# A change to a kernel

A Trainium2 kernel in raw Bass. Each change is traced through the code before it is run; then its result is given, and at the end why.

## The inputs

From the reference program:

~~~python
kernel_name = 'mk_cond_resid_d1_seqx_r4_586c96'
~~~

The reference program's inputs, by name, type and shape:

~~~text
x: float32 [128, 64, 1024]
cond_512: float32 [128, 128]
L0_cond_weights: float32 [4, 64, 64, 3]
L0_cond_biases: float32 [4, 64]
L0_cond_mod_w: float32 [4, 64, 128]
L0_cond_mod_b: float32 [4, 64]
~~~

## The kernel

This version passes the check below. Parts that the changes do not touch are left out, as marked.

~~~python
from contextlib import ExitStack
import concourse.bass as bass
from concourse import mybir
ALU = mybir.AluOpType
ACT = mybir.ActivationFunctionType
F32 = mybir.dt.float32
F32R = mybir.dt.float32r
B = 128
C = 64
NG = 4
NGR = B // NG
NC = NG * C
Q = 2
NQ = B // Q
H = 256
XW = H + 2
EC = 32
XR = 3
XH = 3
TR = 2
YR = 2
NP = 4
NX = 9
JUNK = 12
EPS = 1e-8 * (C * 9)
PROLOGUE = [(0, 0), (0, 1), (0, 2), (0, 3), (0, 4), (0, 5), (0, 6), (1, 0), (1, 1)]
FIRST = [[(1, 2), (1, 3)], [(1, 4), (1, 5), (1, 6)], [(2, 0), (2, 1)], [(2, 2), (2, 3), (3, 0), (3, 1)]]
SLOTS = [[(1, 4), (1, 5), (1, 6)], [(2, 2)], [(2, 3)], [(3, 0), (3, 1)]]
S0, W0, W1, S2, W2, W3, W4 = range(7)
PARTS = [slice(S0, W1 + 1), slice(S2, W3 + 1)]
XO, XE0, XO1 = range(3)
def units_of(b):
    g, i = divmod(b, NG)
    return [(g + d, u) for d, u in (SLOTS if g else FIRST)[i] if g + d < NGR]
ORDER = PROLOGUE + [x for b in range(B) for x in units_of(b)]
PLACE = {x: n for n, x in enumerate(ORDER)}
def build(nc, xin, xe, cw, a2, b1, q3, ed, wt2, wt, m2, m301, eye, out, oute):
    with ExitStack() as ctx:
        def sb(name, shape, dt=F32):
            return ctx.enter_context(nc.sbuf_tensor(name, shape, dt))
        def sem(name):
            return ctx.enter_context(nc.semaphore(name))
        X = sb("X", [128, XR, Q, 4, XW])
        xh = sb("xh", [128, XH, Q, 3, XW], F32R)
        xl = sb("xl", [128, XH, Q, 3, XW], F32R)
        T = sb("T", [128, TR, Q, 2, H])
        Wf = sb("Wf", [128, 2, 7, 128])
        W = sb("W", [128, 2, 7, 2, 2, 2, 128], F32R)
        M = sb("M", [128, 2, 2, 128], F32R)
# ... lines 50 to 56 left out
        ID = sb("ID", [128, 2, 128])
# ... lines 58 to 66 left out
        E = sb("E", [128, 4, 3, 128])
        MS = sb("MS", [128, 2 * 128 + 8])
        EYE = sb("EYE", [128, 128])
        S = sb("S", [128, 4, B])
        DD = sb("DD", [128, 4, B])
        RR = sb("RR", [128, 4, B])
# ... lines 73 to 82 left out
        XE = sb("XE", [128, B, 8])
        EP = sb("EP", [128, B, 3])
        ZE = sb("ZE", [128, EC, 7])
        Y = sb("Y", [128, EC, 12])
        U = sb("U", [128, EC, 10])
        HH = sb("HH", [128, EC, 10])
# ... lines 89 to 93 left out
        WT = Tw[0:64, 0:768].rearrange("p (l t m) -> p l t m", l=4, t=3)
        A2f = Tw[:, 768:1280]
        Cf = Tw[:, 1280:1792].rearrange("p (d m) -> p d m", d=4)
        SQ = X[0:64, XR - 1].rearrange("p q e k -> p (q e k)")[:, 0:1536].rearrange("p (l t m) -> p l t m", l=4, t=3)
        M301 = flat3(Wf, 0, 384)
        eyes = [EYE[:]] + [flat3(Wf, a, a + 128) for a in (384, 512, 640)]
        ST = MS[:, 128:256]
        BB = MS[:, 256:264].rearrange("p (k l) -> p k l", k=2)
        b1w = flat(b1s, 0, 4 * C).rearrange("p (s c) -> p s c", s=4)
        B1hw, B1lw = (t[:].rearrange("p a v b -> p (a v b)") for t in (B1h, B1l))
        XS = flat(b1s, 0, 8 * EC).rearrange("p (b n) -> p b n", n=8)
        XB = flat(b1s, 8 * EC, 15 * EC).rearrange("p (b n) -> p b n", n=7)
        Y2 = flat(RR, 0, 10 * EC).rearrange("p (b n) -> p b n", n=10)
        def psum(name):
            return ctx.enter_context(nc.psum_tensor(name, [128, 512], F32))
        pg = [psum(f"pg{i}") for i in range(NP)]
        pe_ = psum("pe")
        py = [psum(f"py{i}") for i in range(YR)]
        ps = psum("ps")
        pm = ps[:, 0:H]
        RP = pe_[:, 128:512].rearrange("p (l b) -> p l b", l=3)
        kp = pe_[0:64, 128:256]
        scales = {2: pg[3][:, 0:128], 3: pg[2][:, 0:128], 0: ps[:, 0:128], 1: ps[:, 128:256]}
        s_in = {n: sem("i_" + n) for n in ("m2", "m301", "wt2", "wt", "q3", "a2", "cw", "b1", "ed", "xe", "eye")}
        s_x = [sem(f"x{i}") for i in range(XR)]
        s_st = [sem(f"st{i}") for i in range(TR)]
        s_w = [sem("w0"), sem("w1")]
        s_w0, s_w1 = sem("w00"), sem("w01")
        s_h0, s_l0, s_sa = sem("h0"), sem("l0"), sem("sa")
        s_xh, s_xl = sem("xh"), sem("xl")
        s_s, s_cd = sem("s"), sem("cd")
        s_a, s_ae, s_p, s_y, s_eo = (sem(n) for n in ("a", "ae", "p", "y", "eo"))
        s_c, s_ce = sem("c"), sem("ce")
        s_q3f, s_q3h, s_q3l = sem("q3f"), sem("q3h"), sem("q3l")
        s_q2h, s_q2l, s_gh, s_gl, s_wh, s_wl = (sem(n) for n in ("q2h", "q2l", "gh", "gl", "wh", "wl"))
        s_id = sem("id")
        s_e, s_ed = sem("e"), sem("ed")
        s_a2, s_cl, s_b1d = sem("a2l"), sem("cl"), sem("b1d")
        s_pp, s_ch, s_eps, s_ms, s_sq, s_ss, s_rr, s_sc, s_k0, s_b1, s_j, s_ey, s_vh, s_vl, s_k = (
            sem(n) for n in ("pp", "ch", "eps", "ms", "sq", "ss", "rr", "sc", "k0", "b1", "j", "ey", "vh", "vl", "k"))
        PP_S2, PP_E2, PP_S3, PP_S01, PP_B1, PP_E, PP_K1, PP_K2, PP_K3 = range(1, 10)
        SC_S3, SC_D32, SC_D21, SC_D, SC_K2, SC_K3, SC_CV = range(1, 8)
        K_A2, K_B1, K_C, K_K1 = 1, 2, 3, 4
        AT = {2: 0, 0: 1, 1: 2, 3: 3}
        L = {0: 0, 1: 1, 3: 2, 2: 3}
        r32 = lambda ap: ap.bitcast(F32)
        def bc(ap, n):
            return ap.unsqueeze(2).to_broadcast([ap.shape[0], ap.shape[1], n])
        def bc2(ap, n):
            return ap.rearrange("p (a b) -> p a b", a=2).unsqueeze(2).to_broadcast([ap.shape[0], 2, n * C, 2])
        def split_mm(eng, o, wh_, wl_, rh, rl, first, last, onto=False):
            eng.matmul(o, wh_, rh, start=first, stop=False, skip_group_check=onto)
            eng.matmul(o, wh_, rl, start=False, stop=False, skip_group_check=onto)
            return eng.matmul(o, wl_, rh, start=False, stop=last, skip_group_check=onto)
        def lone_mm(eng, o, wh_, wl_, r, first, last):
            eng.matmul(o, wh_, r, start=first, stop=False)
            return eng.matmul(o, wl_, r, start=False, stop=last)
        def lone_low(eng, h, f):
            return eng.tensor_tensor(h, f, r32(h), ALU.subtract)
        gs = lambda ap, g: ap[:, g * NG:(g + 1) * NG]
        bank = lambda ap, v: ap[:, 0:256 * v].rearrange("p (a v m) -> p a v m", a=2, v=v)
        cols = lambda ap: ap.rearrange("p a (m b) -> p a m b", b=2) if len(ap.shape) == 3 else ap.rearrange(
            "p a v (m b) -> p a (v m) b", b=2)
        cnt = lambda g, u: PLACE[g, u] + 1
        q3b = lambda: q3s[:].rearrange("p v o -> p (v o)").unsqueeze(2).to_broadcast([128, 2 * C, 2])
        q3d = lambda g, a: D32[:, g * NG + 2 * a:g * NG + 2 * a + 2].unsqueeze(1).to_broadcast([128, 2 * C, 2])
        taps_of = lambda g, t, k: W[:, g % 2, PARTS[k], t, :, 0].rearrange("p v a m -> p a v m")
        lo, hi = slice(0, 64), slice(64, 128)
        crossed = lambda g: 16 * (NX * (g // 2 + 1) - (3 if g == NGR - 1 else 0))
        block = ctx.enter_context(nc.Block())
        @block.sync
        def _(sp):
            for n, dst, src in (("m2", MS[:], m2),
                                ("m301", M301, m301),
                                ("q3", q3s[:], q3.rearrange("p (k o) -> p k o", k=2)),
                                ("b1", b1w, b1.rearrange("p (s c) -> p s c", s=4)),
                                ("a2", A2f, a2)):
                sp.dma_start(dst, src).then_inc(s_in[n], 16)
            def load(n):
                if n == XR - 1:
                    sp.wait_ge(s_pp, PP_E)
                if n >= XR:
                    sp.wait_ge(s_xl, n - XR + 1)
                sp.dma_start(X[:, n % XR, :, 0:2], xin[n * Q:(n + 1) * Q].rearrange("b p e k -> p b e k")
                             ).then_inc(s_x[n % XR], 16)
            def store(n):
                sp.wait_ge(s_y, Q * (n + 1))
                sp.dma_start(out[n * Q:(n + 1) * Q].rearrange("b p e k -> p b e k"), T[:, n % TR]
                             ).then_inc(s_st[n % TR], 16)
            def cross(g, k):
                w = r32(W[:, g % 2])
                sp.wait_ge(s_wh, 3 * g + k + 1)
                sp.wait_ge(s_wl, 3 * g + k + 1)
                a = slice(0 if g else 1, 2)
                if k == 0:
                    sp.dma_start(w[hi, S0:W1 + 1, :, a, 1], w[lo, S0:W1 + 1, :, a, 0]).then_inc(s_w[g % 2], 16)
                    sp.dma_start(w[lo, S0, :, a, 1], w[hi, W0, :, a, 0]).then_inc(s_w[g % 2], 16)
                    sp.dma_start(w[lo, W1, :, a, 1], w[hi, W0, :, a, 0]).then_inc(s_w[g % 2], 16)
                elif k == 1:
                    sp.dma_start(w[hi, S2:W3 + 1, :, a, 1], w[lo, S2:W3 + 1, :, a, 0]).then_inc(s_w[g % 2], 16)
                    sp.dma_start(w[lo, W2, :, a, 1], w[hi, W1, :, a, 0]).then_inc(s_w[g % 2], 16)
                    sp.dma_start(w[lo, W3:W4 + 1, :, a, 1], w[hi, W2:W3 + 1, :, a, 0]).then_inc(s_w[g % 2], 16)
                else:
                    sp.dma_start(w[lo, W4, :, a, 0], r32(M[lo, :, a])).then_inc(s_w[g % 2], 16)
                    sp.dma_start(w[hi, W4, :, a, 1], r32(M[lo, :, a])).then_inc(s_w[g % 2], 16)
                    sp.dma_start(w[lo, S2, :, a, 1], r32(M[hi, :, a])).then_inc(s_w[g % 2], 16)
            load(0)
            for n, dst, src in (("cw", Cf, cw.rearrange("p (d m) -> p d m", d=4)),
                                ("ed", E[:], ed.rearrange("p (l t m) -> p l t m", l=4, t=3))):
                sp.dma_start(dst, src).then_inc(s_in[n], 16)
            sp.wait_ge(s_k0, K_B1)
            for p in (lo, hi):
                sp.dma_start(r32(B1dh[p, :]), r32(B1hw[lo, 2 * C:11 * C])).then_inc(s_b1d, 16)
            sp.wait_ge(s_b1, 1)
            for p in (lo, hi):
                sp.dma_start(r32(B1dl[p, :]), r32(B1lw[lo, 2 * C:11 * C])).then_inc(s_b1d, 16)
            load(1)
            load(2)
            sp.dma_start(XE[:], xe).then_inc(s_in["xe"], 16)
            w = r32(W[:, 0])
            sp.wait_ge(s_h0, 1)
            sp.wait_ge(s_l0, 1)
            sp.dma_start(w[hi, S0:W1 + 1, :, 0, 1], w[lo, S0:W1 + 1, :, 0, 0]).then_inc(s_w0, 16)
            sp.dma_start(w[lo, S0, :, 0, 1], w[hi, W0, :, 0, 0]).then_inc(s_w0, 16)
            sp.dma_start(w[lo, W1, :, 0, 1], w[hi, W0, :, 0, 0]).then_inc(s_w1, 16)
            for k in range(3):
                cross(0, k)
# ... lines 221 to 243 left out
            for i in range(TR):
                sp.wait_ge(s_st[i], 16 * (len(range(i, NQ, TR)) + (Q - 1 if i == n % TR else 0)))
            sp.wait_ge(s_eo, 16)
        @block.tensor
        def _(pe):
            def taps(b, o, e, js, onto=False):
                g, i = divmod(b, NG)
                n, q = divmod(b, Q)
                for k, (j, start, stop) in enumerate(js):
                    w = [W[:, g % 2, j, t, i // 2].rearrange("p r (o b) -> p (r o) b", b=2)[:, :, i % 2]
                         for t in range(2)]
                    m = split_mm(pe, o, w[0], w[1], xh[:, n % XH, q, e, k:k + H], xl[:, n % XH, q, e, k:k + H], start, stop, onto)
                return m
            def conv_shared(b):
                g, i = divmod(b, NG)
                n, q = divmod(b, Q)
                if b == 0:
                    pe.wait_ge(s_h0, 2)
                    pe.wait_ge(s_l0, 2)
                    pe.wait_ge(s_w0, 16 * 2)
                    pe.wait_ge(s_vh, 2)
                    pe.wait_ge(s_vl, 2)
                elif i == 0 or b == Q:
                    pe.wait_ge(s_wh, 3 * g + 2)
                    pe.wait_ge(s_wl, 3 * g + 2)
                    pe.wait_ge(s_w[g % 2], crossed(g))
                if b == B - NG:
                    pe.wait_ge(s_vh, 3)
                    pe.wait_ge(s_vl, 3)
                if q == 0:
                    pe.wait_ge(s_xh, n + 1)
                    pe.wait_ge(s_xl, n + 1)
                if b:
                    pe.wait_ge(s_ae, b)
                taps(b, pm, XO, ((S0, True, False), (S2, False, False), (W4, False, True))).then_inc(s_a, 1)
            def conv_rest(b):
                pe.wait_ge(s_ae, b + 1)
                if b == 0:
                    pe.wait_ge(s_w1, 16)
                o = py[b % YR]
                taps(b, o[:, H:2 * H], XO1, ((W1, False, False), (W3, False, True)), True)
                taps(b, o[:, 0:H], XE0, ((W0, False, False), (W2, False, False), (W4, False, True)), True).then_inc(s_p, 1)
            def unit(g, u):
                n = PLACE[g, u]
                o = [bank(pg[n % NP], 1)[:, :, 0]] if u in (1, 6) else [bank(pg[n % NP], 2)[:, :, v] for v in range(2)]
                if n >= NP:
# ... lines 290 to 294 left out
                    else:
                        pe.wait_ge(s_ce, n - NP + 1)
                def a_(p, d):
                    return [t[:, 256 * p + 128 * d:256 * p + 128 * d + 128] for t in (A2h, A2l)]
                def b_(o, v, p, first, last):
                    if p < 2:
                        w = [t[:, 2 * v - p + 1].rearrange("p r i -> p (r i)") for t in (B1h, B1l)]
                        return split_mm(pe, o, *w, Q2h[:, :, p], Q2l[:, :, p], first, last)
                    w = [t[:, (0, 4 * C, 7 * C)[v - 1]:(2 * C, 6 * C, 9 * C)[v - 1]] for t in (B1dh, B1dl)]
                    return lone_mm(pe, o, *w, Q2h[:, :, 2], first, last)
                def c_(o, v, p, first, last):
                    d = v - p
                    if p < 3:
                        return split_mm(pe, o, Ch[:, d, :], Cl[:, d, :], Gh[:, :, p], Gl[:, :, p], first, last)
                    return lone_mm(pe, o, Ch[:, 2 + d, :], Cl[:, 2 + d, :], Gh[:, :, 3], first, last)
# ... lines 310 to 344 left out
                elif u == 5:
# ... lines 346 to 350 left out
                    m = c_(o[1], 3, 3, False, True)
                else:
                    m = c_(o[0], 4, 3, True, True)
                m.then_inc(s_c, 1)
            def edge(c, k):
                pe.wait_ge(s_ed, 5 * c + k + 1)
# ... lines 357 to 363 left out
                elif k == 2:
                    for t in range(3):
                        m = pe.matmul(pe_[:, 0:8 * EC], E[:, 2, t, :], U[:, :, t:t + 8], start=t == 0, stop=t == 2)
                else:
                    for t in range(3):
                        m = pe.matmul(pe_[:, 0:3 * EC], E[:, 3, t, :], XB[:, :, t:t + 5:2], start=t == 0, stop=t == 2)
# ... lines 370 to 373 left out
            def scale(l, w):
                return pe.matmul(scales[l], w, ST, start=True, stop=True)
            def energy(o, l):
                for t in range(3):
                    m = pe.matmul(o, SQ[:, AT[l], t], tmp[0:64, L[l], :], start=t == 0, stop=t == 2)
                return m
            pe.wait_ge(s_in["m2"], 16)
            scale(2, MS[:, 0:128]).then_inc(s_pp, 1)
# ... lines 382 to 399 left out
            for l in (0, 1, 3):
                m = energy(py[1][:, L[l] * 128:L[l] * 128 + 128], l)
            m.then_inc(s_pp, 1)
            pe.wait_ge(s_b1, 1)
            for x in PROLOGUE[2:4]:
                unit(*x)
            def constant(w, l):
                for t in range(3):
                    m = pe.matmul(pe_[0:64, 0:128], w(t), tmp[0:64, l, :], start=t == 0, stop=t == 2)
                m.then_inc(s_pp, 1)
            pe.wait_ge(s_in["ed"], 16)
            pe.wait_ge(s_k0, K_K1)
            constant(lambda t: E[0:64, 1, t, 0:64], 0)
            pe.wait_ge(s_cl, 1)
            for x in PROLOGUE[4:7]:
                unit(*x)
            for x in PROLOGUE[7:]:
                unit(*x)
            for i in range(JUNK):
                pe.matmul(py[i % YR][:, :], A2h[:, 0:128], A2h[:, :], start=True, stop=True)
            conv_shared(0)
            pe.wait_ge(s_sc, SC_K2)
            constant(lambda t: WT[:, AT[2], t], 3)
            conv_shared(1)
            for x in FIRST[0]:
                unit(*x)
            pe.wait_ge(s_sc, SC_K3)
            constant(lambda t: WT[:, AT[3], t], 2)
            conv_rest(0)
            for x in FIRST[1]:
                unit(*x)
            conv_rest(1)
            conv_shared(2)
            for x in FIRST[2]:
                unit(*x)
            conv_rest(2)
            conv_shared(3)
            for x in FIRST[3]:
                unit(*x)
            edge(0, 0)
            for b in range(NG, B):
                g, i = divmod(b, NG)
                for x in units_of(b):
                    unit(*x)
                late = b + 1 < B and units_of(b + 1)
                if not late:
                    conv_shared(b)
                conv_rest(b - 1)
                if late:
# ... lines 449 to 453 left out
        def _(act):
# ... lines 455 to 457 left out
            def x_high(n):
                act.wait_ge(s_x[n % XR], 16 * (n // XR + 1))
                act.wait_ge(s_s, n + 1)
                if n >= XH:
                    act.wait_ge(s_p, Q * (n - XH + 1))
                act.copy(xh[:, n % XH], X[:, n % XR, :, 1:4]).then_inc(s_xh, 1)
            def shared_copy(b):
                act.wait_ge(s_a, b + 1)
                if b >= YR:
                    act.wait_ge(s_y, b - YR + 1)
                act.copy(py[b % YR][:, :].rearrange("p (e k) -> p e k", e=2),
                         pm.unsqueeze(1).to_broadcast([128, 2, H])).then_inc(s_ae, 1)
            def result(b):
                n, q = divmod(b, Q)
                act.wait_ge(s_p, b + 1)
                if q == 0 and n >= TR:
                    act.wait_ge(s_st[n % TR], 16 * (n // TR))
                act.activation(T[:, n % TR, q].rearrange("p e k -> p (e k)"), py[b % YR][:, :], ACT.Identity,
                               bias=cv[:, b:b + 1], scale=DD[:, L[3], b:b + 1]).then_inc(s_y, 1)
            def q3_full(g):
                act.wait_ge(s_q3h, g)
                act.wait_ge(s_q3l, 2 * g)
                for i in range(NG):
                    m = act.mul(Q3f[:, i // 2].rearrange("p v (o b) -> p v o b", b=2)[:, :, :, i % 2], q3s[:],
                                D32[:, g * NG + i:g * NG + i + 1])
                m.then_inc(s_q3f, 1)
            def q3_high(g):
                act.wait_ge(s_q3f, g + 1)
                if g:
                    act.wait_ge(s_c, cnt(g - 1, 1))
                act.copy(Q3h[:], Q3f[:]).then_inc(s_q3h, 1)
            def high(g, u):
                act.wait_ge(s_ce, cnt(g, u))
                k = 1 if u == 1 else 2
                src = bank(pg[PLACE[g, u] % NP], k)
                if u < 2:
                    if g:
                        act.wait_ge(s_c, cnt(g - 1, 3))
                    act.copy(Q2h[:, :, 2 * u:2 * u + k], src).then_inc(s_q2h, 1)
                else:
                    if g:
                        act.wait_ge(s_c, cnt(g - 1, 6))
                    act.copy(Gh[:, :, 2 * u - 4:2 * u - 2], src).then_inc(s_gh, 1)
            def w_high(g, k):
                if k < 2:
                    act.wait_ge(s_cd, 2 * g + k + 1)
                    if g >= 2:
                        act.wait_ge(s_p, NG * (g - 1))
                    act.copy(taps_of(g, 0, k), Wf[:, :, PARTS[k]]).then_inc(s_wh, 1)
                else:
                    act.wait_ge(s_ce, cnt(g, 6))
                    if g:
                        act.wait_ge(s_w[(g - 1) % 2], crossed(g - 1))
                    act.copy(M[:, 0], Wf[:, :, W4]).then_inc(s_wh, 1)
            def pair_high(a, k):
                s_ = (s_wh if a else s_h0)
                if k < 2:
                    act.wait_ge(s_cd, k + 1)
                    act.copy(W[:, 0, PARTS[k], 0, a, 0], Wf[:, a, PARTS[k]]).then_inc(s_, 1)
                else:
                    act.wait_ge(s_ce, cnt(0, 6))
                    act.copy(M[:, 0, a], Wf[:, a, W4]).then_inc(s_, 1)
            def square(a, e):
                return act.activation(SQ[:, a:e].rearrange("p l t (d m) -> p (l t) d m", d=2),
                                      WT[:, a:e].rearrange("p l t m -> p (l t) m").unsqueeze(2).to_broadcast(
                                          [64, 3 * (e - a), 2, C]), ACT.Square).then_inc(s_sq, 1)
            def root(r, e):
                return act.activation(r, e, ACT.Abs_reciprocal_sqrt, bias=eps[:, 0:1]).then_inc(s_rr, 1)
            act.wait_ge(s_eps, 1)
            act.activation(RR[:, 0, 0:1], eps[:], ACT.Abs_reciprocal_sqrt)
            act.wait_ge(s_in["wt2"], 16)
            square(0, 1)
            act.wait_ge(s_in["m2"], 16)
            act.wait_ge(s_pp, PP_S2)
            act.activation(tmp[0:64, L[2]], scales[2][0:64], ACT.Square, bias=BB[0:64, 1, 2:3]).then_inc(s_ss, 1)
            act.wait_ge(s_in["wt"], 16)
            square(1, 4)
            act.wait_ge(s_pp, PP_E2)
            root(RR[:, L[2]], pe_[:, 0:128])
            act.wait_ge(s_in["a2"], 16)
            act.copy(A2h[:], A2f).then_inc(s_k0, 1)
            act.wait_ge(s_in["q3"], 16)
            act.wait_ge(s_sc, SC_D32)
            for i in range(NG):
                m = act.mul(Q3h[:, i // 2].rearrange("p v (o b) -> p v o b", b=2)[:, :, :, i % 2], q3s[:], D32[:, i:i + 1])
            m.then_inc(s_q3h, 1)
            act.wait_ge(s_pp, PP_S01)
            for l in (2, 1):
                act.activation(S[:, l], scales[l], ACT.Identity, bias=BB[:, 1, l:l + 1]).then_inc(s_sa, 1)
            act.activation(tmp[0:64, L[3]], S[0:64, 3], ACT.Square)
            for l in (0, 1):
# ... lines 549 to 552 left out
            act.copy(B1hw[:, C:11 * C].rearrange("p (m h c) -> p m h c", m=5, h=2),
                     py[0][:, 0:5 * C].rearrange("p (m c) -> p m c", m=5).unsqueeze(2).to_broadcast([128, 5, 2, C])).then_inc(s_k0, 1)
            act.wait_ge(s_in["cw"], 16)
            act.copy(Ch[:], Cf).then_inc(s_k0, 1)
            high(0, 0)
            high(0, 1)
            act.wait_ge(s_pp, PP_E)
            root(RR[:, 0:3], py[1][:, 0:384].rearrange("p (l b) -> p l b", l=3))
            act.activation(S[:, 0], scales[0], ACT.Identity, bias=BB[:, 1, 0:1]).then_inc(s_sa, 1)
            x_high(0)
            act.wait_ge(s_k, 1)
            act.mul(tmp[:, 0], DD[:, L[1]], BB[:, 0, 0:1]).then_inc(s_k0, 1)
            high(0, 2)
            q3_high(1)
            high(0, 3)
            pair_high(0, 0)
            act.copy(W[lo, 0, W2, 0, 0, 1], Wf[hi, 0, W1])
            pair_high(0, 1)
            pair_high(0, 2)
            act.copy(W[hi, 0, S2:W3 + 1, 0, 0, 1], Wf[lo, 0, S2:W3 + 1])
            m = act.copy(W[lo, 0, W3:W4 + 1, 0, 0, 1], Wf[hi, 0, W2:W3 + 1])
            m.then_inc(s_vh, 1)
            for p, d, r, q in ((lo, W4, 0, lo), (hi, W4, 1, lo), (lo, S2, 1, hi)):
                m = act.copy(W[p, 0, d, 0, 0, r], Wf[q, 0, W4])
            m.then_inc(s_vh, 1)
            for k in range(3):
                pair_high(1, k)
            high(1, 0)
            shared_copy(0)
            high(1, 1)
            shared_copy(1)
            x_high(1)
            high(1, 2)
            high(1, 3)
            q3_high(2)
            act.wait_ge(s_sc, SC_CV)
            result(0)
            w_high(1, 0)
            result(1)
            shared_copy(2)
            w_high(1, 1)
            w_high(1, 2)
            high(2, 0)
            high(2, 1)
            q3_full(3)
            q3_high(3)
            shared_copy(3)
            x_high(2)
            high(2, 2)
            high(2, 3)
            high(3, 0)
            high(3, 1)
            q3_full(4)
            for b in range(NG, B):
                g, i = divmod(b, NG)
# ... lines 608 to 621 left out
                for x in units_of(b):
                    if x[1] == 4:
                        w_high(x[0], 1)
                        w_high(x[0], 2)
                        if last:
                            for p, d, r, q in ((lo, W4, 0, lo), (hi, W4, 1, lo), (lo, S2, 1, hi)):
                                m = act.copy(W[p, (g + 1) % 2, d, 0, :, r], Wf[q, :, W4])
                            m.then_inc(s_vh, 1)
                if i == 1 and g + 3 < NGR:
# ... lines 631 to 636 left out
        def _(pool):
# ... lines 638 to 642 left out
            for d in range(2):
                pool.memset(r32(W[lo, d, W0, :, :, 1]), 0.0)
            for r in range(XR - 1):
                pool.memset(X[:, r, :, 3, XW - 1:XW], 0.0)
            pool.wait_ge(s_in["eye"], 16)
            for k, e in ((6.0, 1), (15.0, 2), (20.0, 3)):
                m = pool.tensor_scalar(eyes[e], EYE[:], k, None, ALU.mult)
            m.then_inc(s_ey, 1)
            for t in (ZE, Y, U, HH):
                m = pool.memset(t[:], 0.0)
            m.then_inc(s_ms, 1)
            pool.wait_ge(s_ms, 2)
            def q3_full(g):
                if g:
                    pool.wait_ge(s_q3h, g)
                    pool.wait_ge(s_q3l, 2 * g)
                for a in range(2):
                    m = pool.tensor_tensor(Q3f[:, a].rearrange("p v (o b) -> p (v o) b", b=2), q3b(), q3d(g, a), ALU.mult)
                m.then_inc(s_q3f, 1)
            def q3_low(g):
                pool.wait_ge(s_q3h, g + 1)
                pool.tensor_tensor(Q3l[:], Q3f[:, :, 0], r32(Q3h[:, :, 0]), ALU.subtract).then_inc(s_q3l, 1)
                pool.wait_ge(s_q3l, 2 * g + 1)
                lone_low(pool, Q3h[hi, :, 1], Q3f[hi, :, 1]).then_inc(s_q3l, 1)
                pool.wait_ge(s_q3l, 2 * g + 2)
            def identity(g):
                if g:
                    pool.wait_ge(s_ce, cnt(g - 1, 5))
                pool.tensor_tensor(cols(ID[:]), EYE[:, 0:C].unsqueeze(1).unsqueeze(3).to_broadcast([128, 2, C, 2]),
                                   bc2(gs(inv3, g), 1), ALU.mult).then_inc(s_id, 1)
            def columns(n):
                pool.wait_ge(s_x[n % XR], 16 * (n // XR + 1))
                if n == XR - 1:
                    pool.memset(X[:, n, :, 3, XW - 1:XW], 0.0)
                x = X[:, n % XR]
                pool.tensor_tensor(x[:, :, 3, 0:XW - 1], x[:, :, 0, 1:XW], x[:, :, 1, 0:XW - 1], ALU.subtract)
                pool.tensor_tensor(x[:, :, 2], x[:, :, 0], x[:, :, 1], ALU.subtract).then_inc(s_s, 1)
            def x_low(n):
                pool.wait_ge(s_xh, n + 1)
                pool.tensor_tensor(xl[:, n % XH], X[:, n % XR, :, 1:4], r32(xh[:, n % XH]), ALU.subtract).then_inc(s_xl, 1)
            pool.wait_ge(s_sc, SC_D21)
            columns(0)
            pool.wait_ge(s_k0, K_C)
            pool.tensor_tensor(Cl[:], Cf, r32(Ch[:]), ALU.subtract).then_inc(s_cl, 1)
            q3_full(1)
            pool.wait_ge(s_k, 1)
            x_low(0)
            pool.wait_ge(s_sc, SC_D)
            identity(0)
            q3_low(1)
            pool.wait_ge(s_vl, 2)
            pool.wait_ge(s_c, cnt(1, 1))
            columns(1)
            q3_full(2)
# ... lines 697 to 709 left out
        def _(dve):
            chain = [0]
            def link(ins):
                chain[0] += 1
                ins.then_inc(s_ch, 1)
                dve.wait_ge(s_ch, chain[0])
            def reached(ins):
                ins.then_inc(s_sc, 1)
            tt = dve.tensor_tensor
            bias = lambda l: BB[:, 0, l:l + 1]
            def x_low(n):
                dve.wait_ge(s_xh, n + 1)
                tt(xl[:, n % XH], X[:, n % XR, :, 1:4], r32(xh[:, n % XH]), ALU.subtract).then_inc(s_xl, 1)
            def full(g, u):
                n = PLACE[g, u]
                dve.wait_ge(s_c, n + 1)
                k = 1 if u in (1, 6) else 2
                src = cols(bank(pg[n % NP], k))
                if u < 2:
                    m = tt(src, src, bc2(gs(D21, g), k), ALU.mult)
                elif u < 4:
                    m = tt(src, src, bc2(gs(D10c, g), k), ALU.mult)
                elif u < 6:
                    if g:
                        dve.wait_ge(s_wh, 3 * g)
                        dve.wait_ge(s_wl, 3 * g)
                    v = slice(W0, W1 + 1) if u == 4 else slice(W2, W3 + 1)
                    m = tt(cols(Wf[:, :, v]), src, bc2(gs(S[:, 0], g), k), ALU.mult)
                    if u == 5:
                        link(m)
                        if g < 2:
                            return
                        dve.wait_ge(s_id, g + 1)
                        m = tt(Wf[lo, :, W2], Wf[lo, :, W2], ID[lo], ALU.add)
                else:
                    dve.wait_ge(s_cd, 2 * g + 2)
                    m = tt(cols(Wf[lo, :, W4:W4 + 1]), cols(bank(pg[n % NP], 1)[lo]), bc2(gs(S[lo, 0], g), k), ALU.mult)
                m.then_inc(s_ce, 1)
            def low(g, u):
                k = 1 if u == 1 else 2
                src = bank(pg[PLACE[g, u] % NP], k)
                if u == 0:
                    dve.wait_ge(s_q2h, 2 * g + 1)
                    tt(Q2l[:], src, r32(Q2h[:, :, 0:2]), ALU.subtract).then_inc(s_q2l, 1)
                elif u == 1:
                    dve.wait_ge(s_q2h, 2 * g + 2)
                    lone_low(dve, Q2h[hi, :, 2], src[hi, :, 0]).then_inc(s_q2l, 1)
                elif u == 2:
                    dve.wait_ge(s_gh, 2 * g + 1)
                    tt(Gl[:, :, 0:2], src, r32(Gh[:, :, 0:2]), ALU.subtract).then_inc(s_gl, 1)
                else:
                    dve.wait_ge(s_gh, 2 * g + 2)
                    tt(Gl[:, :, 2], src[:, :, 0], r32(Gh[:, :, 2]), ALU.subtract).then_inc(s_gl, 1)
                    lone_low(dve, Gh[hi, :, 3], src[hi, :, 1]).then_inc(s_gl, 1)
            def w_sum(g, k):
                if k == 0:
                    dve.wait_ge(s_ce, cnt(g, 4))
                    tt(Wf[:, :, S0], Wf[:, :, W0], Wf[:, :, W1], ALU.add).then_inc(s_cd, 1)
                else:
                    dve.wait_ge(s_ce, cnt(g, 5))
                    tt(Wf[:, :, S2], Wf[:, :, W2], Wf[:, :, W3], ALU.add)
                    tt(Wf[hi, :, W4], Wf[hi, :, W1], Wf[hi, :, W2], ALU.add).then_inc(s_cd, 1)
            def w_low(g, k):
                dve.wait_ge(s_wh, 3 * g + k + 1)
                if k < 2:
                    m = tt(taps_of(g, 1, k), Wf[:, :, PARTS[k]], r32(taps_of(g, 0, k)), ALU.subtract)
                else:
                    m = tt(M[:, 1], Wf[:, :, W4], r32(M[:, 0]), ALU.subtract)
                m.then_inc(s_wl, 1)
            def edge_in(c):
                cs = slice(c * EC, (c + 1) * EC)
                tt(XS, XE[:, cs, :], bc(S[:, 0, cs], 8), ALU.mult).then_inc(s_ed, 1)
            def edge(c, k, half):
                cs = slice(c * EC, (c + 1) * EC)
                got = lambda a, n: pe_[:, a * EC:(a + n) * EC].rearrange("p (b n) -> p b n", n=n)
                if half == 0:
                    dve.wait_ge(s_e, 4 * c + k + 1)
                    if k == 0:
                        link(tt(Y1[:, :, 0:6], got(0, 6), bc(b0z[:, cs], 6), ALU.add))
                    elif k == 1:
                        v = Y1[:, :, 0:11]
                        tt(v[:, :, 0:11:2], got(0, 6), bc(S[:, 1, cs], 6), ALU.mult)
                        link(tt(v[:, :, 1:10:2], got(6, 5), bc(S[:, 1, cs], 5), ALU.mult))
                        link(dve.tensor_scalar(Y[:, :, 1:12], v, BB[:, 0, 1:2], None, ALU.add))
                    elif k == 2:
                        v = Y1[:, :, 0:8]
                        link(tt(v, got(0, 8), bc(DD[:, L[2], cs], 8), ALU.mult))
                        link(dve.tensor_scalar(HH[:, :, 2:10], v, BB[:, 0, 2:3], None, ALU.add))
                    else:
                        link(tt(Y1[:, :, 0:3], got(0, 3), bc(DD[:, L[3], cs], 3), ALU.mult))
                elif k == 0:
                    tt(ZE[:, :, 1:7], Y1[:, :, 0:6], bc(D10[:, cs], 6), ALU.mult).then_inc(s_ed, 1)
                elif k == 1:
                    link(tt(Y1[:, :, 0:11], Y[:, :, 1:12], Y[:, :, 0:11], ALU.add))
                    link(tt(Y2[:, :, 0:10], Y1[:, :, 1:11], Y1[:, :, 0:10], ALU.add))
                    link(tt(Y1[:, :, 0:9], Y2[:, :, 1:10], Y2[:, :, 0:9], ALU.add))
                    dve.scalar_tensor_tensor(out=U[:, :, 1:10], in0=Y1[:, :, 0:9], scalar=0.25, in1=bc(S[:, 2, cs], 9),
                                             op0=ALU.mult, op1=ALU.mult).then_inc(s_ed, 1)
                elif k == 2:
                    link(tt(Y1[:, :, 0:9], HH[:, :, 1:10], HH[:, :, 0:9], ALU.add))
                    link(tt(Y2[:, :, 0:8], Y1[:, :, 1:9], Y1[:, :, 0:8], ALU.add))
                    link(tt(Y1[:, :, 0:7], Y2[:, :, 1:8], Y2[:, :, 0:7], ALU.add))
                    dve.scalar_tensor_tensor(out=XB, in0=Y1[:, :, 0:7], scalar=0.125, in1=bc(S[:, 3, cs], 7),
                                             op0=ALU.mult, op1=ALU.mult).then_inc(s_ed, 1)
                else:
                    dve.scalar_tensor_tensor(out=EP[:, cs], in0=Y1[:, :, 0:3], scalar=BB[:, 0, 3:4], in1=XE[:, cs, 1:4],
                                             op0=ALU.add, op1=ALU.add).then_inc(s_ed, 1)
                    if c + 1 < B // EC:
                        edge_in(c + 1)
            def newton(l, e, t):
                link(dve.scalar_tensor_tensor(out=t, in0=e, scalar=EPS, in1=RR[:, l], op0=ALU.add, op1=ALU.mult))
                link(dve.scalar_tensor_tensor(out=t, in0=t, scalar=-0.5, in1=RR[:, l], op0=ALU.mult, op1=ALU.mult))
                return dve.scalar_tensor_tensor(out=DD[:, l], in0=t, scalar=1.5, in1=RR[:, l], op0=ALU.add, op1=ALU.mult)
            def pair_low(a, k):
                dve.wait_ge(s_wh if a else s_h0, k + 1)
                if k < 2:
                    m = tt(W[:, 0, PARTS[k], 1, a, 0], Wf[:, a, PARTS[k]], r32(W[:, 0, PARTS[k], 0, a, 0]), ALU.subtract)
                else:
                    m = tt(M[:, 1, a], Wf[:, a, W4], r32(M[:, 0, a]), ALU.subtract)
                m.then_inc(s_wl if a else s_l0, 1)
            def pair_lows(k):
                if k == 1:
                    for p, d, q, e in ((hi, slice(S2, W3 + 1), lo, slice(S2, W3 + 1)), (lo, slice(W2, W2 + 1), hi, slice(W1, W1 + 1)),
                                       (lo, slice(W3, W4 + 1), hi, slice(W2, W3 + 1))):
                        m = tt(W[p, 0, d, 1, 0, 1], Wf[q, 0, e], r32(W[q, 0, e, 0, 0, 0]), ALU.subtract)
                else:
                    dve.wait_ge(s_h0, 3)
                    for p, d, r, q in ((lo, W4, 0, lo), (hi, W4, 1, lo), (lo, S2, 1, hi)):
                        m = tt(W[p, 0, d, 1, 0, r], Wf[q, 0, W4], r32(M[q, 0, 0]), ALU.subtract)
                m.then_inc(s_vl, 1)
            def units_full(g):
                full(g, 4)
                w_sum(g, 0)
                full(g, 5)
                w_low(g, 0)
                dve.wait_ge(s_id, g + 1)
                tt(Wf[lo, :, W2], Wf[lo, :, W2], ID[lo], ALU.add).then_inc(s_ce, 1)
                w_sum(g, 1)
                full(g, 6)
                w_low(g, 1)
            dve.memset(r32(A2h[:]), 0.0).then_inc(s_j, 1)
            for d in range(2):
                dve.memset(r32(W[hi, d, W4, :, :, 0]), 0.0)
            stt = dve.scalar_tensor_tensor
            two = lambda ap: ap.rearrange("p (l b) -> p l b", l=2)
            dve.wait_ge(s_in["m2"], 16)
            dve.wait_ge(s_rr, 1)
            link(newton(L[2], pe_[:, 0:128], tmp[:, L[2]]))
            dve.wait_ge(s_pp, PP_S3)
            reached(dve.tensor_scalar(S[:, 3], scales[3], BB[:, 1, 3:4], None, ALU.add))
            dve.wait_ge(s_sc, SC_S3)
            reached(tt(D32[:], DD[:, L[2]], S[:, 3], ALU.mult))
# ... lines 862 to 870 left out
            tt(Q3l[:], Q3f[:, :, 0], r32(Q3h[:, :, 0]), ALU.subtract).then_inc(s_q3l, 1)
            lone_low(dve, Q3h[hi, :, 1], Q3f[hi, :, 1]).then_inc(s_q3l, 1)
            dve.wait_ge(s_sa, 2)
            reached(tt(D21[:], S[:, 1], S[:, 2], ALU.mult))
            dve.wait_ge(s_sc, SC_D21)
            full(0, 0)
            full(0, 1)
            dve.wait_ge(s_k0, K_B1)
            dve.wait_ge(s_ms, 1)
            tt(B1lw[:, C:11 * C].rearrange("p (m h c) -> p m h c", m=5, h=2),
               py[0][:, 0:5 * C].rearrange("p (m c) -> p m c", m=5).unsqueeze(2).to_broadcast([128, 5, 2, C]),
               r32(B1hw[:, C:11 * C]).rearrange("p (m h c) -> p m h c", m=5, h=2), ALU.subtract).then_inc(s_b1, 1)
            low(0, 0)
            low(0, 1)
            dve.wait_ge(s_rr, 2)
            link(newton(slice(0, 3), py[1][:, 0:384].rearrange("p (l b) -> p l b", l=3), RP))
            stt(out=D10c[:], in0=DD[:, L[0]], scalar=1.0 / 32.0, in1=DD[:, L[1]], op0=ALU.mult, op1=ALU.mult).then_inc(s_k, 1)
            dve.wait_ge(s_k, 1)
            full(0, 2)
            reached(stt(out=inv3[:], in0=py[1][:, 256:384], scalar=EPS, in1=DD[:, L[3]], op0=ALU.add, op1=ALU.mult))
            stt(out=b0z[:], in0=py[1][:, 0:128], scalar=EPS, in1=DD[:, L[0]], op0=ALU.add, op1=ALU.mult)
            full(0, 3)
            low(0, 2)
            low(0, 3)
            dve.wait_ge(s_sa, 3)
            full(0, 4)
            w_sum(0, 0)
            full(0, 5)
            pair_low(0, 0)
            dve.wait_ge(s_id, 1)
            tt(Wf[lo, :, W2], Wf[lo, :, W2], ID[lo], ALU.add).then_inc(s_ce, 1)
            w_sum(0, 1)
            full(0, 6)
            pair_low(0, 1)
            pair_lows(1)
            pair_lows(2)
            full(1, 0)
            dve.wait_ge(s_pp, PP_K1)
            link(stt(out=kp, in0=pe_[0:64, 0:128], scalar=0.5, in1=D21[lo], op0=ALU.mult, op1=ALU.mult))
            reached(stt(out=tmp[lo, 3], in0=S[lo, 2], scalar=BB[lo, 0, 1:2], in1=kp, op0=ALU.mult, op1=ALU.add))
            full(1, 1)
            pair_low(1, 0)
            low(1, 0)
            low(1, 1)
            dve.wait_ge(s_pp, PP_K2)
            link(stt(out=kt[lo], in0=pe_[0:64, 0:128], scalar=2.0, in1=DD[lo, L[2], :], op0=ALU.mult, op1=ALU.mult))
            link(dve.tensor_scalar(kt[lo], kt[lo], BB[lo, 0, 2:3], None, ALU.add))
            reached(tt(tmp[lo, 2], kt[lo], S[lo, 3, :], ALU.mult))
            pair_low(1, 1)
            pair_low(1, 2)
            full(1, 2)
            full(1, 3)
            low(1, 2)
            low(1, 3)
            dve.wait_ge(s_pp, PP_K3)
            link(tt(cv[lo], pe_[0:64, 0:128], DD[lo, L[3], :], ALU.mult))
            link(dve.tensor_scalar(cv[lo], cv[lo], BB[lo, 0, 3:4], None, ALU.add))
            reached(dve.tensor_copy(cv[hi], cv[lo]))
            units_full(1)
            w_low(1, 2)
            full(2, 0)
            full(2, 1)
            low(2, 0)
            low(2, 1)
            tt(D10[:], DD[:, L[0]], DD[:, L[1]], ALU.mult)
            dve.tensor_scalar(b0z[:], b0z[:], bias(0), None, ALU.mult)
            dve.wait_ge(s_in["xe"], 16)
            dve.wait_ge(s_ms, 2)
            edge_in(0)
            full(2, 2)
            dve.wait_ge(s_xl, 2)
            x_low(2)
            full(2, 3)
            low(2, 2)
            low(2, 3)
            full(3, 0)
            full(3, 1)
            low(3, 0)
            low(3, 1)
            for b in range(NG, B):
# ... lines 951 to 958 left out
                for x in us:
                    full(*x)
                    if x[1] in (4, 5):
                        w_sum(x[0], x[1] - 4)
                if not first and b % Q == 1 and n < NQ:
                    x_low(n)
# ... lines 965 to 969 left out
                elif i == 1 and g + 1 < NGR:
                    w_low(g + 1, 2)
                    if g + 2 == NGR:
                        for p, d, r, q in ((lo, W4, 0, lo), (hi, W4, 1, lo), (lo, S2, 1, hi)):
                            m = tt(W[p, (g + 1) % 2, d, 1, :, r], Wf[q, :, W4], r32(M[q, 0]), ALU.subtract)
                        m.then_inc(s_vl, 1)
                if i == 2:
# ... lines 977 to 980 left out
def layouts(x, cond_512, w, bia, mw, mb):
    import numpy as np
    f = np.float32
    B, C, L = x.shape
# ... lines 985 to 1022 left out
_ORDER = ["xin", "xe", "cw", "a2", "b1", "q3", "ed", "wt2", "wt", "m2", "m301", "eye"]
def kernel(x, cond_512, L0_cond_weights, L0_cond_biases, L0_cond_mod_w, L0_cond_mod_b):
# ... lines 1025 to 1031 left out
    args = [nc.dram_tensor(f"in_{n}", d[n].shape, F32, kind="ExternalInput").ap() for n in _ORDER]
    out = nc.dram_tensor("out_0", (B, 128, 2, H), F32, kind="ExternalOutput").ap()
    oute = nc.dram_tensor("out_1", (128, B, 3), F32, kind="ExternalOutput").ap()
# ... lines 1035 to 1042 left out
~~~

## The check

Each version is built for the chip and then run in the instruction-level simulator with its race detector on. The run must end, and the outputs must be finite and agree with the reference within bounds. A version can fail by a data race, a semaphore race, a deadlock, NaN or inf, wrong values, a read of memory that it has not written, or a refusal by the build. The simulator fills memory that was never written with NaN and refuses most reads of bytes that still belong to an earlier tile.

## Change 1, to the kernel above

~~~diff
--- before.py
+++ after.py
@@ -119,7 +119,7 @@
         s_st = [sem(f"st{i}") for i in range(TR)]
         s_w = [sem("w0"), sem("w1")]
         s_w0, s_w1 = sem("w00"), sem("w01")
-        s_h0, s_l0, s_sa = sem("h0"), sem("l0"), sem("sa")
+        s_h0, s_l0, s_sa, s_c0, s_c1 = (sem(n) for n in ("h0", "l0", "sa", "c0", "c1"))
         s_xh, s_xl = sem("xh"), sem("xl")
         s_s, s_cd = sem("s"), sem("cd")
         s_a, s_ae, s_p, s_y, s_eo = (sem(n) for n in ("a", "ae", "p", "y", "eo"))
@@ -421,6 +421,8 @@
             pe.wait_ge(s_sc, SC_K2)
             constant(lambda t: WT[:, AT[2], t], 3)
             conv_shared(1)
+            pe.wait_ge(s_cd, 2)
+            pe.wait_ge(s_c1, 1)
             for x in FIRST[0]:
                 unit(*x)
             pe.wait_ge(s_sc, SC_K3)
@@ -512,10 +514,13 @@
             def pair_high(a, k):
                 s_ = (s_wh if a else s_h0)
                 if k < 2:
-                    act.wait_ge(s_cd, k + 1)
+                    act.wait_ge(s_cd if a else s_c0, k + 1)
                     act.copy(W[:, 0, PARTS[k], 0, a, 0], Wf[:, a, PARTS[k]]).then_inc(s_, 1)
                 else:
-                    act.wait_ge(s_ce, cnt(0, 6))
+                    if a:
+                        act.wait_ge(s_c1, 1)
+                    else:
+                        act.wait_ge(s_ce, cnt(0, 6))
                     act.copy(M[:, 0, a], Wf[:, a, W4]).then_inc(s_, 1)
             def square(a, e):
                 return act.activation(SQ[:, a:e].rearrange("p l t (d m) -> p (l t) d m", d=2),
@@ -575,11 +580,12 @@
             for p, d, r, q in ((lo, W4, 0, lo), (hi, W4, 1, lo), (lo, S2, 1, hi)):
                 m = act.copy(W[p, 0, d, 0, 0, r], Wf[q, 0, W4])
             m.then_inc(s_vh, 1)
-            for k in range(3):
-                pair_high(1, k)
             high(1, 0)
             shared_copy(0)
+            pair_high(1, 0)
             high(1, 1)
+            pair_high(1, 1)
+            pair_high(1, 2)
             shared_copy(1)
             x_high(1)
             high(1, 2)
@@ -668,6 +674,8 @@
             def identity(g):
                 if g:
                     pool.wait_ge(s_ce, cnt(g - 1, 5))
+                if g == 1:
+                    pool.wait_ge(s_cd, 2)
                 pool.tensor_tensor(cols(ID[:]), EYE[:, 0:C].unsqueeze(1).unsqueeze(3).to_broadcast([128, 2, C, 2]),
                                    bc2(gs(inv3, g), 1), ALU.mult).then_inc(s_id, 1)
             def columns(n):
@@ -820,6 +828,25 @@
                 link(dve.scalar_tensor_tensor(out=t, in0=e, scalar=EPS, in1=RR[:, l], op0=ALU.add, op1=ALU.mult))
                 link(dve.scalar_tensor_tensor(out=t, in0=t, scalar=-0.5, in1=RR[:, l], op0=ALU.mult, op1=ALU.mult))
                 return dve.scalar_tensor_tensor(out=DD[:, l], in0=t, scalar=1.5, in1=RR[:, l], op0=ALU.add, op1=ALU.mult)
+            def pair_full(a, u):
+                n = PLACE[0, u]
+                dve.wait_ge(s_c, n + 1)
+                sc = S[:, 0, 2 * a:2 * a + 2]
+                if u == 5:
+                    src = pg[n % NP][:, :].rearrange("p (a v m b) -> p a (v m) b", a=2, v=2, b=2)[:, a]
+                    return link(tt(Wf[:, a, W2:W3 + 1].rearrange("p v (m b) -> p (v m) b", b=2), src,
+                                   sc.unsqueeze(1).to_broadcast([128, 2 * C, 2]), ALU.mult))
+                src = pg[n % NP][lo, 0:256].rearrange("p (a m b) -> p a m b", a=2, b=2)[:, a]
+                return tt(Wf[lo, a, W4].rearrange("p (m b) -> p m b", b=2), src, sc[lo].unsqueeze(1).to_broadcast([64, C, 2]), ALU.mult)
+            def pair_sums(a):
+                m = tt(Wf[lo, a, W2], Wf[lo, a, W2], ID[lo, a], ALU.add)
+                if a:
+                    link(m)
+                else:
+                    m.then_inc(s_ce, 1)
+                    dve.wait_ge(s_ce, cnt(0, 5))
+                tt(Wf[:, a, S2], Wf[:, a, W2], Wf[:, a, W3], ALU.add)
+                return tt(Wf[hi, a, W4], Wf[hi, a, W1], Wf[hi, a, W2], ALU.add)
             def pair_low(a, k):
                 dve.wait_ge(s_wh if a else s_h0, k + 1)
                 if k < 2:
@@ -894,13 +921,13 @@
             low(0, 3)
             dve.wait_ge(s_sa, 3)
             full(0, 4)
-            w_sum(0, 0)
-            full(0, 5)
+            dve.wait_ge(s_ce, cnt(0, 4))
+            tt(Wf[:, 0, S0], Wf[:, 0, W0], Wf[:, 0, W1], ALU.add).then_inc(s_c0, 1)
+            pair_full(0, 5)
             pair_low(0, 0)
             dve.wait_ge(s_id, 1)
-            tt(Wf[lo, :, W2], Wf[lo, :, W2], ID[lo], ALU.add).then_inc(s_ce, 1)
-            w_sum(0, 1)
-            full(0, 6)
+            pair_sums(0).then_inc(s_c0, 1)
+            pair_full(0, 6).then_inc(s_ce, 1)
             pair_low(0, 1)
             pair_lows(1)
             pair_lows(2)
@@ -909,6 +936,10 @@
             link(stt(out=kp, in0=pe_[0:64, 0:128], scalar=0.5, in1=D21[lo], op0=ALU.mult, op1=ALU.mult))
             reached(stt(out=tmp[lo, 3], in0=S[lo, 2], scalar=BB[lo, 0, 1:2], in1=kp, op0=ALU.mult, op1=ALU.add))
             full(1, 1)
+            tt(Wf[:, 1, S0], Wf[:, 1, W0], Wf[:, 1, W1], ALU.add).then_inc(s_cd, 1)
+            pair_full(1, 5)
+            pair_sums(1).then_inc(s_cd, 1)
+            pair_full(1, 6).then_inc(s_c1, 1)
             pair_low(1, 0)
             low(1, 0)
             low(1, 1)
~~~

### Trace

1. The hunks in order.
 - Semaphores: `s_c0` and `s_c1` are added.
 - Tensor queue: after `conv_shared(1)`, waits on `s_cd >= 2` and `s_c1 >= 1` precede `FIRST[0]`.
 - `pair_high`: a=0 waits on `s_c0` for k<2; a=1 waits on `s_cd`, and on `s_c1` for k=2.
 - Scalar order: `pair_high(1, 0)` moves after `shared_copy(0)`, and `pair_high(1, 1)`, `pair_high(1, 2)` after `high(1, 1)`.
 - `identity(1)` gains a wait on `s_cd >= 2`.
 - Vector helpers `pair_full` and `pair_sums` touch Wf, the pg banks, ID, S, `s_ce` and `s_ch`.
 - Vector stream: group 0 is done for a=0 first, and the a=1 half follows `full(1, 1)`.

2. PSUM slots. PLACE is (0,0..6)=0..6, (1,0)=7, (1,1)=8, then FIRST[0]=(1,2),(1,3)=9,10, and (1,4),(1,5),(1,6)=11,12,13. With NP=4, (0,5) is in pg[1], (0,6) in pg[2], (1,0) in pg[3], (1,1) in pg[0]. Unit (1,2) reuses pg[1] and (1,3) reuses pg[2]. The late a=1 reads are from pg[1] and pg[2]. Is the overwrite held back? The Tensor queue waits `s_cd >= 2` and `s_c1 >= 1` before `FIRST[0]`. `pair_full(1, 6)` signals `s_c1` at its completion, and the pg[1] read is linked earlier. Both reads precede the overwrite.

3. `s_ce` counts. `full(0, 4)` makes 5. Before, `full(0,5)` returned without incrementing for g<2, and the ID add made 6; `full(0,6)` made 7. Now `pair_sums(0)` increments to 6 and `pair_full(0, 6)` to 7. `cnt(0,5)`=6 and `cnt(0,6)`=7, so the numbering is preserved. `pair_full(0, 5)` is linked, so its completion precedes the ID add. `full(1,0)` makes 8 and `full(1,1)` makes 9. `pair_full(1, 6)` increments only `s_c1`. `full(1,2)` makes 10.

4. `s_cd` counts. Before: `w_sum(0,0)` gave 1 and `w_sum(0,1)` gave 2. Now the a=1 S0 sum gives 1 and `pair_sums(1)` gives 2. Later groups start at 3 as before. `full(0,6)`'s wait on `s_cd >= 2`, which ordered W4's high/low sums, is gone; its uses: the lo half of W4 is written by `pair_full`, the hi half by `pair_sums`, disjoint partitions. Does `s_ce >= 7` cover the hi W4 write for `pair_high(0, 2)`? On Scalar, `pair_high(0, 1)` first waits `s_c0 >= 2`, which is that hi write's increment. For a=1, `pair_high(1, 1)` waits `s_cd >= 2` before `pair_high(1, 2)`. Covered.

5. Same-engine read-after-write. `tt(Wf[:, 0, S0]...)` has a wait on `s_ce >= 5`. For a=1 the S0 sum reads W0, W1 written by `full(0,4)`, already waited. In `pair_sums(0)`, S2 reads W2 after waiting `s_ce >= 6`; W3 came from the linked write. The hi W4 sum reads W1 and W2 hi, both settled. For a=1 `link(m)` waits on the add. `link` returns None, and `pair_full(a, 5)` returns that None, but its callers ignore the result. `m.then_inc` is not called after a link.

 S2's own tt has no increment, as in `w_sum`: its completion is carried by the following instruction on the in-order queue. Does `s_c0` at 2 imply S2 is written? The Trainium skill says Vector is strict FIFO; `w_sum` relies on the same signalled follower, and the checker accepted that shape.

6. Vector readers of Wf: `pair_low(0, 0)` waits `s_h0 >= 1`, from `pair_high(0, 0)`, which waits `s_c0 >= 1`. It reads S0, W0, W1 of a=0, settled. `pair_low(0, 1)` waits `s_h0 >= 2`, after `s_c0 >= 2`. `pair_lows(2)` waits `s_h0 >= 3`, after `s_ce >= 7`, so W4 lo is complete. `pair_lows(1)` reads Wf hi W1, W2 and lo S2, W3 of a=0, settled.

7. Scalar copies between halves: `act.copy(W[lo, 0, W2, 0, 0, 1], Wf[hi, 0, W1])` follows `pair_high(0, 0)`, which needs `s_c0 >= 1`; W1 came with `s_ce >= 5`, already ahead. Lo S2, W3 and hi W2, W3 at a=0 follow `pair_high(0, 2)`. All are settled.

8. Deadlock trace. Scalar after group a=0: `high(1, 0)` needs `s_ce >= 8`, from `full(1,0)`, which needs `s_c >= 8`. Unit (1,0) at n=7 needs a `s_ce` at least 4 and whatever u=0 of group 1 needs; those lines are partly unseen. Vector reaches `full(1,0)` after `pair_lows(2)`, needing `s_h0 >= 3`; Scalar supplies it.
 - `shared_copy(0)` needs `s_a >= 1` from `conv_shared(0)`, which waits `s_h0 >= 2`, `s_l0 >= 2`, `s_w0 >= 32`, `s_vh >= 2`, `s_vl >= 2`, `s_xh >= 1`, `s_xl >= 1`. None needs a=1 work. `s_w0` comes from the sync queue after `s_h0 >= 1`, `s_l0 >= 1`.
 - Then `pair_high(1, 0)` needs `s_cd >= 1`: Vector after `PP_K1` and `full(1, 1)`. `PP_K1` comes from `constant(..., 0)` in the prologue. `full(1,1)` needs `s_c >= 9`. Unit (1,1) at pg[0] needs unit (0,4) consumed, `s_ce >= 5`. Available.
 - Vector then reads pg[1] and pg[2], completes `s_cd` 2 and `s_c1`, and waits in `pair_low(1, 0)` on `s_wh >= 1`, given by `pair_high(1, 0)`.
 - `high(1, 1)` needs `s_ce >= 9`, done. `low(1, 0)` waits `s_q2h >= 3`, `low(1, 1)` waits 4; `high(1, 0)` and `high(1, 1)` supply them.
 - Vector waits `PP_K2`, given by `constant(…, 3)` after `SC_K2`, before the new Tensor waits. `SC_K2` is `reached` before the a=1 block's S0 sum. The Tensor queue then runs `conv_shared(1)`: b=1, i=1, not Q; it waits `s_ae >= 1` from `shared_copy(0)`, supplied before `pair_high(1, 0)`. Good.

9. `conv_shared(1)` uses i=1: i//2=0, so a=0 only. `conv_rest(0)` likewise, with `s_w1`. b=2 equals Q and waits `s_wh >= 2`, `s_wl >= 2` and `crossed(0)`; it uses a=1. Are `cross(0, k)` writes still fed? They wait `s_wh`, `s_wl` at 1, 2, 3, all from a=1 halves. `pair_low(1, 1)` and `(1, 2)` follow `PP_K2`, `s_wh` 2 and 3 from Scalar before `shared_copy(1)`. No cycle appears.

10. ID and Pool. `identity(1)` overwrites all of ID. Its former guard was `s_ce >= cnt(0,5)`, now reached with only `ID[lo, 0]` read. The added `s_cd >= 2` comes after the a=1 add was linked, closing that. Can Pool block something on this? Pool's prior jobs `q3_low(1)`, `columns(1)`, `q3_full(2)` appear in printed order; the position of `identity(1)` is left out. `s_cd` 2 depends on `s_c >= 9` and on `PP_K1`. Unit (1,1) presumably needs Q3 data of group 1, delivered by `q3_low(1)` before the printed cut, since Pool itself waits `s_c, cnt(1, 1)` there. So no loop.

11. Group 1 Wf overwrite. `full(1, 4)` waits `s_wh >= 3` and `s_wl >= 3`, so all a=1 readers are done. The a=0 readers `pair_high(0,*)` and the `s_vh` copies are earlier on Scalar than the a=1 copies. `full(1,6)` waits `s_cd >= 4`. Unchanged.

12. Operands and scale indices. Group 0 in `bc2` splits four columns as a=2, b=2; `S[:, 0, 2*a:2*a+2]` picks the same. In `pair_full` u=5, the pg view `[128, 512]` as a, v*m, b with m=64: 2·2·64·2=512. Does `"p (a v m b) -> p a (v m) b"` match `bank(…,2)` ordering a, v, m? Yes, and `[:, a]` gives `[128, 128, 2]`, matching `2 * C`=128 and the Wf view over two taps. For u=6, `[lo, 0:256]` as a, m=64, b gives `[64, 64, 2]`; the scale broadcasts to `[64, C, 2]`. `ID[lo, a]` is `[64,128]`, matching `Wf[lo, a, W2]`. `sc[lo]` slices partitions of the AP. The hi W4 slices are `[64,128]`. One PSUM input each, legal for Vector.

13. PSUM bank conflict. While Vector reads pg[1]/pg[2] late, Tensor may be in unit (1,0)/pg[3], (1,1)/pg[0], conv into ps, or constant into `pe_`. Scalar's `high(1, 0)` reads pg[3] and `high(1, 1)` pg[0]. `scales` aliases pg[2], pg[3] only early. No shared bank. Does `pair_full(1, 6)` trail its `s_c >= 7` wait? Yes, unit (0,6) long complete.

14. Semaphore counting hazard. `s_cd` is incremented by Vector only, `s_c0` and `s_c1` likewise, each monotone. `s_ch` increments are each waited at once. The left-out unit lines for n>=NP with u special cases cannot be checked, but the `s_ce` numbering is unchanged. For n=9, 10 any `s_ce` wait of 6, 7 is met early, and the added waits supply the rest.

15. Weighing. No fault was met. The riskiest access is the late a=1 read of pg[1] and pg[2], closed by `pe.wait_ge(s_c1, 1)` ahead of `FIRST[0]`; the ID overwrite is closed by `pool.wait_ge(s_cd, 2)`. The remaining doubt is in left-out lines of `unit` and of the Pool stream. The forecast is a pass.

Verdict before the run: it passes the check (chance of passing: 82 in 100).

### Result

The version passed the check. It also gave the right result on a Trainium2 chip.

## Why change 1 passed

A near version failed with a data race:

~~~text
RaceCondition: Single-core race (core 0)
READ(ID) without proper synchronization with prior op WRITE(ID) which is Pool instruction #35, but this READ is only synchronized with Pool instructions through #30.
Prior Instruction I-8757 :  PL TensorTensor wait:S[ce]>=6 out=[dt.float32@ID_set:[[256, 128], [1, 256]]] in=[dt.float32@EYE_set:[[128, 128], [0, 2], [1, 64], [0, 2]], dt.float32@inv3_set+4:[[128, 128], [2, 2], [0, 64], [1, 2]]] op=AluOpType.mult  update:S[id]++1
[cut]
~~~

From that version to this one:

~~~diff
--- before.py
+++ after.py
@@ -675,4 +675,6 @@
                 if g:
                     pool.wait_ge(s_ce, cnt(g - 1, 5))
+                if g == 1:
+                    pool.wait_ge(s_cd, 2)
                 pool.tensor_tensor(cols(ID[:]), EYE[:, 0:C].unsqueeze(1).unsqueeze(3).to_broadcast([128, 2, C, 2]),
                                    bc2(gs(inv3, g), 1), ALU.mult).then_inc(s_id, 1)
~~~

The change splits group 0's work on `Wf` after `full(0, 4)` into two halves, and the second half's add, `tt(Wf[lo, a, W2], Wf[lo, a, W2], ID[lo, a], ALU.add)` with a=1, now comes after `full(1, 1)`. The first half's add alone raises `s_ce` to 6, which is `cnt(0, 5)`. So the old guard in `identity(1)`, `pool.wait_ge(s_ce, cnt(g - 1, 5))`, opens while `ID[lo, 1]` is still to be read.

The added `pool.wait_ge(s_cd, 2)` closes this. The second increment of `s_cd` comes from the last instruction of `pair_sums(1)`, and before it the a=1 add is passed to `link(m)`, so Vector has waited for that read to complete. The rule comes from the code.

The near version lacks only that wait. Its message names a Pool write of ID held by `wait:S[ce]>=6` and a READ(ID) that is synchronized only with earlier Pool instructions. The message does not print the reader; likely it is the a=1 add.

The other late reads, of pg[1] and pg[2], are held ahead of units (1, 2) and (1, 3) by `pe.wait_ge(s_cd, 2)` and `pe.wait_ge(s_c1, 1)`.

The trace in hindsight. The forecast was right. Step 10 decided it: the old guard is reached "with only `ID[lo, 0]` read", and `s_cd` at 2 follows the linked a=1 add. The near version's race confirms that. Step 15 ranked the pg[1] and pg[2] reads as riskiest and ID second; the run printed shows only the ID fault, and removal of the Tensor waits is not run.

One step is false in a detail. Step 13 says that Tensor may be in unit (1,0) or (1,1) while Vector reads pg[1] and pg[2] late; `full(1, 1)` waits for `s_c >= 9` before those reads, so both units have completed. Its "No shared bank" holds for the late reads. The lists in steps 6 and 7 are also short: `pair_lows(1)` reads lo W2 and hi W3 too, and the Scalar copy of `S2:W3 + 1` reads lo W2; these are settled by the same waits.

Steps 8, 10 and 14 rested on left-out lines of `unit` and of the Pool stream, step 10 with "presumably". The pass settles the deadlock doubt for this build.

To carry over. When one instruction's work is split so that part of its reads move later, check every wait on the old count that guarded overwriting of its operands, as `identity(1)` did for ID, and find the increment that follows the last moved read.
